# A change to a kernel

A Trainium2 kernel in Tile for eight cores. Each change is traced through the code before it is run; then its result is given, and at the end why.

## The inputs

From the reference program:

~~~python
kernel_name = 'mk_decoder_postln_d1_seqx_r2_c605c0'
~~~

The reference program's inputs, by name, type and shape, before any split over the cores:

~~~text
x: bfloat16 [8, 512, 512]
ctx_1024: bfloat16 [8, 120, 512]
L0_attn_Wq: bfloat16 [512, 512]
L0_attn_Wk: bfloat16 [512, 512]
L0_attn_Wv: bfloat16 [512, 512]
L0_attn_Wo: bfloat16 [512, 512]
L0_attn_bo: bfloat16 [512]
L0_xattn_Wq: bfloat16 [512, 512]
L0_xattn_bq: bfloat16 [512]
L0_xattn_Wk: bfloat16 [512, 512]
L0_xattn_bk: bfloat16 [512]
L0_xattn_Wv: bfloat16 [512, 512]
L0_xattn_bv: bfloat16 [512]
L0_xattn_Wo: bfloat16 [512, 512]
L0_xattn_bo: bfloat16 [512]
L0_ffn_Wq: bfloat16 [512, 512]
L0_ffn_keys: bfloat16 [4, 128, 2, 64]
L0_ffn_down_embed: bfloat16 [8192, 512]
L0_ffn_up_embed: bfloat16 [8192, 512]
L0_ffn_Wg: bfloat16 [2048, 512]
L0_ffn_Wu: bfloat16 [2048, 512]
L0_ffn_Wd: bfloat16 [512, 2048]
~~~

## The kernel

This version passes the check below.

~~~python
import numpy as np
import ml_dtypes
import concourse.bass as bass
import concourse.tile as tile
from concourse import mybir
BF = mybir.dt.bfloat16
F32 = mybir.dt.float32
U32 = mybir.dt.uint32
ACT = mybir.ActivationFunctionType
ALU = mybir.AluOpType
AX = mybir.AxisListType
N_CORES = 8
EPS = 1e-5
NG = 8
PLAN = [((0, 18), (18, 44), (66, 30), (62, 40)), ((8, 37), (45, 50), (105, 30), (106, 40)),
        ((35, 45), (85, 50), (145, 30), (150, 38)), ((75, 50), (130, 50), (180, 20), (190, 38))]
def input_shard_spec():
    cores = ("core_a", "core_b", "hbm")
    spec = {"x": (cores, None, None), "ctx_1024": (cores, None, None), "L0_ffn_Wd": (None, cores)}
    for n in ("L0_attn_Wq", "L0_attn_Wk", "L0_attn_Wv", "L0_attn_Wo", "L0_xattn_Wq", "L0_xattn_Wk", "L0_xattn_Wv",
              "L0_xattn_Wo", "L0_ffn_Wq", "L0_ffn_Wg", "L0_ffn_Wu"):
        spec[n] = (cores, None) if n in ("L0_ffn_Wg", "L0_ffn_Wu") else (("core_a", "core_b"), "hbm")
    return spec
def _consts():
    bf = ml_dtypes.bfloat16
    p = np.arange(128)
    ident = np.eye(128, dtype=np.float32)
    rotT = np.zeros((128, 128), np.float32)
    for j in range(64):
        rotT[2 * j + 1, 2 * j] = -1.0
        rotT[2 * j, 2 * j + 1] = 1.0
    sel = np.zeros((128, 4, 128), np.float32)
    for g in range(4):
        for c in range(4):
            sel[32 * g + c, c, :] = 1.0
    keep = np.where(p[None, :] >= p[:, None], 3.0e38, 0.0).astype(np.float32)
    inv = 1.0 / 10000.0 ** (np.arange(0, 32, 2, dtype=np.float32) / 32.0)
    ang = np.arange(512, dtype=np.float32)[None, :] * inv[(p % 32) // 2][:, None]
    cs = np.cos(ang).astype(np.float32)
    sn = np.sin(ang).astype(np.float32)
    mneg = np.where(p[:, None] >= p[None, :], 0.0, -320000.0).astype(np.float32)
    io8 = np.tile(np.arange(8, dtype=np.float32)[None, :], (128, 1))
    cb = np.concatenate([ident, rotT, sel.reshape(128, 512), keep, cs, mneg], axis=1).astype(bf)
    cf = np.concatenate([sn, io8], axis=1).astype(np.float32)
    return cb, cf
def kernel(tc: tile.TileContext, ins: dict, outs: list) -> None:
    nc = tc.nc
    V, S, G, T = nc.vector, nc.scalar, nc.gpsimd, nc.tensor
    out = outs[0]
    x_d = ins["x"][0]
    ctx_d = ins["ctx_1024"][0]
    cb_np, cf_np = _consts()
    cb_d = nc.inline_tensor(cb_np, "const_b")
    cf_d = nc.inline_tensor(cf_np, "const_f")
    from contextlib import ExitStack
    es = ExitStack()
    with es:
        const = es.enter_context(tc.sbuf_pool(name="const", bufs=1))
        wpool = es.enter_context(tc.sbuf_pool(name="w", bufs=1))
        work = es.enter_context(tc.sbuf_pool(name="work", bufs=2))
        ps_s = es.enter_context(tc.psum_pool(name="ps_s", bufs=4))
        ps_c = es.enter_context(tc.psum_pool(name="ps_c", bufs=2))
        ps_m = es.enter_context(tc.psum_pool(name="ps_m", bufs=1))
        ps_y = es.enter_context(tc.psum_pool(name="ps_y", bufs=1))
        dram = es.enter_context(tc.tile_pool(name="dram", bufs=1, space=bass.MemoryType.DRAM))
        table = dram.tile([8192, 1024], BF, name="table")
        stage_cm = tc.sbuf_pool(name="stage", bufs=1)
        stage = stage_cm.__enter__()
        GROUP = [list(range(8))]
        idt = const.tile([128, 128], BF, name="idt")
        nc.sync.dma_start(out=idt[:], in_=cb_d[:, 0:128])
        n1 = stage.tile([128, 4, 256], BF, name="n3", bufs=2)
        for a, wn in enumerate(("L0_attn_Wq", "L0_attn_Wk", "L0_attn_Wv", "L0_attn_Wo")):
            (nc.scalar if a % 2 == 0 else nc.sync).dma_start(out=n1[:, a, :], in_=ins[wn][:, :])
        x_b = const.tile([128, 4, 512], BF, name="x_b")
        nc.scalar.dma_start(out=x_b[:], in_=x_d.rearrange("(c p) d -> p c d", p=128))
        cb = const.tile([128, 1536], BF, name="cb")
        nc.sync.dma_start(out=cb[:, 128:1536], in_=cb_d[:, 128:1536])
        cf = const.tile([128, 520], F32, name="cf")
        nc.scalar.dma_start(out=cf[:], in_=cf_d[:, :])
        ident = idt[:]
        rotT = cb[:, 128:256]
        sel = cb[:, 256:768].rearrange("p (c n) -> p c n", c=4)
        keep = cb[:, 768:896]
        cosT = cb[:, 896:1408]
        sinT = cf[:, 0:512]
        mneg = cb[:, 1408:1536]
        id4 = const.tile([128, 128, 4], BF, name="id4")
        V.tensor_copy(id4[:], ident.unsqueeze(2).to_broadcast([128, 128, 4]))
        ident4 = id4[:]
        io8 = cf[:, 512:520]
        evac_n = [0]
        def evac(dst, src, scale=None):
            evac_n[0] += 1
            if scale is not None:
                S.activation(dst, src, ACT.Copy, scale=scale)
            elif evac_n[0] % 2:
                S.copy(dst, src)
            else:
                V.tensor_copy(dst, src)
        def gather_all(dst, src):
            with tc.collective(replica_groups=GROUP, shared_outs=[dst], sems=1) as cc:
                (recv,) = cc.sems
                cc.remote_dma_broadcast_einops(dst, src, remote_sem=recv, repeat="R p f -> S p R f")
                cc.wait_inc(recv, 16, acquire=[dst])
        def transpose_into(dst, srcs):
            n = srcs[0].shape[0]
            pt = ps_c.tile([128, 4, 128], BF, name="C")
            for k, src in enumerate(srcs):
                T.transpose(pt[:, k, 0:n], src, ident[0:n, 0:n])
            return pt[:, 0:len(srcs), 0:n]
        E1h = []
        for a in range(2):
            m1 = stage.tile([128, 4, 128], BF, name="m1", bufs=2)
            evac(m1[:], transpose_into(None, [n1[:, 2 * a + b, k * 128:(k + 1) * 128] for b in range(2) for k in range(2)]))
            E1 = (stage, wpool)[a].tile([128, 8, 512], BF, name="E1%d" % a)
            gather_all(E1[:], m1[:].rearrange("p j o -> p (j o)"))
            E1h.append(E1[:].rearrange("p (c h) (w k o) -> p w h k c o", h=2, w=2, k=2))
        def lhs_w(E, w, c, k):
            return E[:, w, k // 2, k % 2, c, :]
        def rhs_w(E, w, k):
            return E[:, w, k // 2, k % 2]
        xT = stage.tile([128, 4, 512], BF, name="xT")
        for c in range(4):
            evac(xT[:, c, :], transpose_into(None, [x_b[:, t, c * 128:(c + 1) * 128] for t in range(4)]).rearrange("p a b -> p (a b)"))
        n2 = stage.tile([128, 5, 256], BF, name="n2")
        for a, wn in enumerate(("L0_xattn_Wk", "L0_xattn_Wv", "L0_xattn_Wq", "L0_xattn_Wo", "L0_ffn_Wq")):
            nc.sync.dma_start(out=n2[:, a, :], in_=ins[wn][:, :])
        m2 = stage.tile([128, 10, 128], BF, name="m2")
        for js in ((0, 1, 2, 3), (4, 5, 6, 7), (8, 9)):
            evac(m2[:, js[0]:js[-1] + 1, :], transpose_into(None, [n2[:, j // 2, (j % 2) * 128:(j % 2 + 1) * 128] for j in js]))
        E2 = wpool.tile([128, 8, 1280], BF, name="E2")
        gather_all(E2[:], m2[:].rearrange("p j o -> p (j o)"))
        E2v = E2[:].rearrange("p (c h) (w k o) -> p w h k c o", h=2, w=5, k=2)
        pid = nc.sync.partition_id()
        tview = table[:, :].rearrange("(r p a j) d -> a p r (j d)", r=8, p=128, a=4)
        for a in range(4):
            tp, tn, tb = ((work, "P", 2), (work, "P", 2), (work, "P2", 1), (work, "act", 1))[a]
            tt = tp.tile([128, 2048], BF, name=tn, bufs=tb)
            tt = tt[:].rearrange("p (j d) -> p j d", j=2)
            for j, wn in enumerate(("L0_ffn_down_embed", "L0_ffn_up_embed")):
                src = ins[wn][bass.ds(pid * 1024, 1024), :].rearrange("(p a j) d -> a p j d", p=128, a=4)[a]
                nc.sync.dma_start(out=tt[:, :, j * 512:(j + 1) * 512], in_=src)
            gather_all(tview[a], tt.rearrange("p j d -> p (j d)"))
        brow = const.tile([128, 512], BF, name="brow")
        for g, wn in enumerate(("L0_attn_bo", "L0_xattn_bo", "L0_xattn_bv", "L0_xattn_bq")):
            nc.scalar.dma_start(out=brow[32 * g:32 * g + 1, :], in_=ins[wn][:].unsqueeze(0))
        def ones(g, n=128):
            return sel[32 * g:32 * g + 1, 0, 0:n]
        bk = const.tile([128, 4], BF, name="bk")
        with nc.allow_non_contiguous_dma("small bias"):
            nc.scalar.dma_start(out=bk[:], in_=ins["L0_xattn_bk"][:].rearrange("(c p) -> p c", p=128))
        SC2 = float(32 ** -0.5)
        kT = const.tile([128, 4, 512], BF, name="kT")
        qT_all = const.tile([128, 4, 512], BF, name="qT_all")
        v_a = const.tile([128, 4, 16, 33], BF, name="v_a")
        G.memset(v_a[:], 1.0)
        m_bufs = []
        for n in range(2):
            mb = const.tile([128, 128], BF, name="m_sb%d" % n)
            G.memset(mb[:], 0.0)
            m_bufs.append(mb)
        def rsqrt(dst, var):
            ve = work.tile([128, 1], F32, name="ve")
            V.tensor_scalar(ve[:], var, EPS, None, ALU.add)
            yi = work.tile([128, 1], U32, name="yi")
            V.tensor_scalar(yi[:], ve[:].bitcast(U32), -0.5, 1597463007.0, ALU.mult, ALU.add)
            cur = yi[:].bitcast(F32)
            a = work.tile([128, 1], F32, name="nra")
            b = work.tile([128, 1], F32, name="nrb")
            for n in range(2):
                V.scalar_tensor_tensor(a[:], cur, ve[:], cur, ALU.mult, ALU.mult)
                V.tensor_scalar(b[:], a[:], -0.5, 1.5, ALU.mult, ALU.add)
                if n < 1:
                    nx = work.tile([128, 1], F32, name="nrc")
                    V.tensor_tensor(nx[:], cur, b[:], ALU.mult)
                    cur = nx[:]
                else:
                    V.tensor_tensor(dst, cur, b[:], ALU.mult)
        def layernorm_stats(y):
            st = work.tile([128, 6], F32, name="st")
            V.bn_stats(st[:], y)
            ag = work.tile([128, 2], F32, name="ag")
            V.bn_aggr(ag[:], st[:])
            rs = work.tile([128, 1], F32, name="rs")
            rsqrt(rs[:], ag[:, 1:2])
            nm = work.tile([128, 1], F32, name="nm")
            V.scalar_tensor_tensor(nm[:], ag[:, 0:1], -1.0, rs[:], ALU.mult, ALU.mult)
            return ag, rs, nm
        def attention(i, qT, keys, vals, nkt, kp, masked_tile):
            self_attn = kp == 128
            ps, pn = (ps_m, "mm") if self_attn else (ps_c, "C")
            m_sb = m_bufs[0 if self_attn else 1]
            m_v = m_sb[:].rearrange("p (g c) -> p g c", g=4)
            if self_attn:
                nk = nkt * 128
                for c in range(4):
                    sp = [ps_s.tile([128, 512], F32, name="S") for g in range(4)]
                    for g in range(4):
                        T.matmul(sp[g][:, 0:nk], lhsT=qT[32 * g:32 * g + 32, c, :],
                                 rhs=keys[32 * g:32 * g + 32, c, 0:nk], start=True, stop=False)
                    for g in range(4):
                        T.matmul(sp[g][:, nk - 128:nk], lhsT=ident, rhs=mneg, start=False, stop=True)
                        V.tensor_reduce(m_v[:, g, c:c + 1], sp[g][:, 0:nk], AX.X, ALU.max, negate=True)
                    yield
                    yield
            else:
                for gp2 in range(2):
                    sp = [ps_c.tile([128, 512], F32, name="C") for j in range(2)]
                    sv = [s[:].rearrange("p (c k) -> p c k", c=4)[:, :, 0:kp] for s in sp]
                    for c in range(4):
                        for j in range(2):
                            g = gp2 * 2 + j
                            T.matmul(sv[j][:, c, :], lhsT=qT[32 * g:32 * g + 32, c, :],
                                     rhs=keys[32 * g:32 * g + 32, c, 0:kp], start=(c == 0 or not masked_tile), stop=not masked_tile)
                    if masked_tile:
                        for j in range(2):
                            T.matmul(sv[j], lhsT=ident, rhs=mneg[:, 0:kp].unsqueeze(1).to_broadcast([128, 4, kp]),
                                     start=False, stop=True)
                    for j in range(2):
                        V.tensor_reduce(m_v[:, 2 * gp2 + j, 0:4], sv[j], AX.X, ALU.max, negate=True)
                    yield
            mp = ps.tile([128, 4, 128], BF, name=pn)
            T.transpose(mp[:, 0, :], m_sb[:], ident)
            mT = work.tile([128, 128], BF, name="mT")
            V.tensor_copy(mT[:], mp[:, 0, :])
            o_sb = work.tile([128, 512], BF, name="o_sb")
            yield
            def normalize(ov, h0):
                rc = work.tile([128, 8], F32, name="rc")
                V.reciprocal(rc[:], ov[:, :, 32])
                V.tensor_tensor(o_sb[:, h0 * 32:h0 * 32 + 256].rearrange("p (h e) -> p h e", h=8), ov[:, :, 0:32],
                                rc[:].unsqueeze(2).to_broadcast([128, 8, 32]), ALU.mult)
            if self_attn:
                for c in range(4):
                    Pt = work.tile([128, 2048], BF, name="P", bufs=2)
                    P = Pt[:, 0:4 * nk].rearrange("p (g k q) -> p g k q", g=4, k=nkt)
                    sp = [ps_s.tile([128, 512], F32, name="S") for g in range(4)]
                    for kt in range(nkt):
                        for g in range(4):
                            r = slice(32 * g, 32 * g + 32)
                            T.matmul(sp[g][:, kt * 128:(kt + 1) * 128], lhsT=keys[r, c, kt * 128:(kt + 1) * 128],
                                     rhs=qT[r, c, :], start=(kt == 0), stop=False)
                    for kt in range(nkt):
                        for g in range(4):
                            r = slice(32 * g, 32 * g + 32)
                            T.matmul(sp[g][:, kt * 128:(kt + 1) * 128], lhsT=sel[r, c, :],
                                     rhs=mT[r, :], start=False, stop=(kt == nkt - 1))
                    for g in range(4):
                        S.activation(P[:, g].rearrange("p k q -> p (k q)"), sp[g][:, 0:nk], ACT.Exp, scale=1.0 / 32.0)
                    yield
                    yield
                    pm = P[:, :, nkt - 1, :]
                    V.tensor_tensor(pm, pm, keep.unsqueeze(1).to_broadcast([128, 4, 128]), ALU.min)
                    if c % 2 == 0:
                        o = ps_m.tile([128, 512], F32, name="mm")
                        ov = o[:, 0:264].rearrange("p (h e) -> p h e", h=8)
                    for g in range(4):
                        for kt in range(nkt):
                            T.matmul(ov[:, (c % 2) * 4 + g, :], lhsT=P[:, g, kt, :], rhs=vals[:, kt, 4 * c + g, :],
                                     start=(kt == 0), stop=(kt == nkt - 1))
                    if c % 2 == 1:
                        normalize(ov, 8 * (c // 2))
                        yield
            else:
                Pt = work.tile([128, 2048], BF, name="P2", bufs=1)
                P = Pt[0:kp].rearrange("p (h q) -> p h q", h=16)
                for gp2 in range(2):
                    sp = [ps_c.tile([128, 512], F32, name="C") for j in range(2)]
                    for c in range(4):
                        for j in range(2):
                            g = gp2 * 2 + j
                            r = slice(32 * g, 32 * g + 32)
                            T.matmul(sp[j][0:kp, c * 128:(c + 1) * 128], lhsT=keys[r, c, 0:kp], rhs=qT[r, c, :],
                                     start=(c == 0), stop=False)
                    for c in range(4):
                        for j in range(2):
                            g = gp2 * 2 + j
                            r = slice(32 * g, 32 * g + 32)
                            T.matmul(sp[j][0:kp, c * 128:(c + 1) * 128], lhsT=sel[r, c, 0:kp], rhs=mT[r, :],
                                     start=False, stop=(c == 3))
                    pd = P.rearrange("p (c g) q -> p g c q", g=4)
                    for j in range(2):
                        S.activation(pd[:, 2 * gp2 + j], sp[j][0:kp, :].rearrange("p (c q) -> p c q", c=4), ACT.Exp, scale=SC2)
                    yield
                if masked_tile:
                    V.tensor_tensor(P, P, keep[0:kp, :].unsqueeze(1).to_broadcast([kp, 16, 128]), ALU.min)
                for hf in range(2):
                    o = ps_c.tile([128, 512], F32, name="C")
                    ov = o[:, 0:264].rearrange("p (h e) -> p h e", h=8)
                    for hh in range(8):
                        T.matmul(ov[:, hh, :], lhsT=P[:, hf * 8 + hh, :], rhs=vals[0:kp, 0, hf * 8 + hh, :],
                                 start=True, stop=True)
                    normalize(ov, 8 * hf)
                yield
            return transpose4(o_sb[:], "oT", ps, pn)
        def transpose4(src, name, ps, pn):
            pt = ps.tile([128, 4, 128], BF, name=pn)
            for c in range(4):
                T.transpose(pt[:, c, :], src[:, c * 128:(c + 1) * 128], ident)
            dst = work.tile([128, 4, 128], BF, name=name, bufs={"hT": 3, "oT": 2}.get(name, 1))
            S.copy(dst[:], pt[:])
            return dst
        ctx_b = stage.tile([128, 512], BF, name="ctx_b")
        nc.sync.dma_start(out=ctx_b[0:120, :], in_=ctx_d)
        k2T = const.tile([128, 4, 120], BF, name="k2T")
        v2 = const.tile([128, 1, 16, 33], BF, name="v2")
        G.memset(v2[:], 1.0)
        kn = stage.tile([128, 2, 4, 64], BF, name="kn")
        for p in range(2):
            nc.sync.dma_start(out=kn[:, p], in_=ins["L0_ffn_keys"][:, :, p, :].rearrange("h k n -> k h n"))
        keysT = const.tile([128, 2, 2, 128], BF, name="keysT")
        def prep_cross():
            ctxT = stage.tile([128, 4, 120], BF, name="ctxT")
            V.tensor_copy(ctxT[:], transpose_into(None, [ctx_b[0:120, c * 128:(c + 1) * 128] for c in range(4)]))
            pk = ps_c.tile([128, 512], F32, name="C")
            pkv = pk[:].rearrange("p (c k) -> p c k", c=4)
            for c in range(4):
                for i in range(4):
                    T.matmul(pkv[:, c, 0:120], lhsT=lhs_w(E2v, 0, c, i), rhs=ctxT[:, i, :],
                             start=(i == 0), stop=(i == 3))
            V.tensor_tensor(k2T[:], pkv[:, :, 0:120], bk[:].unsqueeze(2).to_broadcast([128, 4, 120]), ALU.add)
            pv = ps_c.tile([128, 512], F32, name="C")
            for i in range(4):
                T.matmul(pv[0:120, :], lhsT=ctxT[:, i, :], rhs=rhs_w(E2v, 1, i), start=(i == 0), stop=False)
            T.matmul(pv[0:120, :], lhsT=ones(2, 120), rhs=brow[64:65, :], start=False, stop=True)
            S.copy(v2[0:120, 0, :, 0:32], pv[0:120, :].rearrange("p (h e) -> p h e", h=16))
        def prep_route():
            V.tensor_copy(keysT[:].rearrange("p a b k -> p (a b) k"), transpose_into(None, [
                kn[:, p, 2 * hh:2 * hh + 2, :].rearrange("k r n -> k (r n)") for p in range(2) for hh in range(2)]))
        def qkv():
            for c in range(4):
                for w, dst in ((0, qT_all), (1, kT)):
                    pq = ps_s.tile([128, 512], F32, name="S")
                    for k in range(4):
                        T.matmul(pq[:], lhsT=lhs_w(E1h[0], w, c, k), rhs=xT[:, k, :], start=(k == 0), stop=(k == 3))
                    qb = stage.tile([128, 512], BF, name="qb", bufs=2)
                    S.copy(qb[:], pq[:])
                    pr = ps_c.tile([128, 512], F32, name="C")
                    T.matmul(pr[:], lhsT=rotT, rhs=qb[:], start=True, stop=True)
                    t1 = stage.tile([128, 512], BF, name="t1", bufs=2)
                    t2 = stage.tile([128, 512], BF, name="t2", bufs=2)
                    V.tensor_tensor(t1[:], qb[:], cosT, ALU.mult)
                    V.tensor_tensor(t2[:], pr[:], sinT, ALU.mult)
                    V.tensor_tensor(dst[:, c, :], t1[:], t2[:], ALU.add)
            for i in range(4):
                pv = ps_s.tile([128, 512], F32, name="S")
                for k in range(4):
                    T.matmul(pv[:], lhsT=xT[:, k, i * 128:(i + 1) * 128], rhs=rhs_w(E1h[1], 0, k), start=(k == 0), stop=(k == 3))
                S.copy(v_a[:, i, :, 0:32], pv[:].rearrange("p (h e) -> p h e", h=16))
        def out_proj_ln(oT, WT, g, resid_b, resid, nm_):
            ps, pn = (ps_m, "mm") if nm_ == "x1" else (ps_c, "C")
            py = ps.tile([128, 512], F32, name=pn)
            T.matmul(py[:], lhsT=ones(g), rhs=brow[32 * g:32 * g + 1, :], start=True, stop=False)
            if resid_b is not None:
                T.matmul(py[:], lhsT=ident, rhs=resid_b, start=False, stop=False)
            for c in range(4):
                T.matmul(py[:], lhsT=oT[:, c, :], rhs=WT(c), start=False, stop=(c == 3))
            if resid is not None:
                y = work.tile([128, 512], F32, name="y", bufs=1)
                V.tensor_tensor(y[:], py[:], resid[:], ALU.add)
            else:
                y = py
            yield
            ag, rs, nm = layernorm_stats(y[:])
            xnb = work.tile([128, 512], BF, name=nm_ + "b", bufs=3 if nm_ == "x2" else 2)
            S.activation(xnb[:], y[:], ACT.Identity, bias=nm[:], scale=rs[:])
            xn = work.tile([128, 512], F32, name=nm_, bufs=1 if nm_ == "x2" else 2)
            if nm_ == "x2":
                V.tensor_scalar(xn[:], y[:], ag[:, 0:1], rs[:], ALU.subtract, ALU.mult)
            else:
                S.activation(xn[:], y[:], ACT.Identity, bias=nm[:], scale=rs[:])
            yield
            return xn, xnb
        def self_block(i):
            oT = yield from attention(i, qT_all[:, :, i * 128:(i + 1) * 128], kT, v_a, i + 1, 128, True)
            yield
            st[i]["x1"] = yield from out_proj_ln(oT, lambda c: rhs_w(E1h[1], 1, c), 0, x_b[:, i, :], None, "x1")
        def cross_block(i):
            x1, x1b = st[i]["x1"]
            x1T = transpose4(x1b[:], "x1T", ps_c, "C")
            yield
            pq = ps_c.tile([128, 512], F32, name="C")
            for c in range(4):
                for k in range(4):
                    T.matmul(pq[:, c * 128:(c + 1) * 128], lhsT=lhs_w(E2v, 2, c, k),
                             rhs=x1T[:, k, :], start=(c == 0 and k == 0), stop=False)
            for c in range(4):
                T.matmul(pq[:, c * 128:(c + 1) * 128], lhsT=brow[96:97, c * 128:(c + 1) * 128], rhs=ones(3), start=False, stop=(c == 3))
            q2 = work.tile([128, 4, 128], BF, name="q2", bufs=1)
            S.copy(q2[:], pq[:].rearrange("p (c t) -> p c t", c=4))
            yield
            oT = yield from attention(i, q2, k2T, v2, 1, 120, i == 0)
            yield
            st[i]["x2"] = yield from out_proj_ln(oT, lambda c: rhs_w(E2v, 3, c), 1, None, x1, "x2")
        def route(i):
            x2, x2b = st[i]["x2"]
            x2lo = work.tile([128, 512], BF, name="x2lo", bufs=3)
            V.tensor_tensor(x2lo[:], x2[:], x2b[:], ALU.subtract)
            hT = transpose4(x2b[:], "hT", ps_c, "C")
            lT = transpose4(x2lo[:], "lT", ps_c, "C")
            st[i]["hT"] = hT
            yield
            pq = ps_c.tile([128, 512], F32, name="C")
            for c in range(4):
                for k in range(4):
                    for n, src in ((0, hT), (1, lT)):
                        T.matmul(pq[:, c * 128:(c + 1) * 128], lhsT=lhs_w(E2v, 4, c, k),
                                 rhs=src[:, k, :], start=(k == 0 and n == 0), stop=(k == 3 and n == 1))
            qh = work.tile([128, 512], BF, name="qh", bufs=1)
            S.copy(qh[:], pq[:])
            ql = work.tile([128, 512], BF, name="ql", bufs=1)
            V.tensor_tensor(ql[:], pq[:], qh[:], ALU.subtract)
            yield
            sm = [ps_c.tile([128, 512], F32, name="C") for r in range(2)]
            for p in range(2):
                for hh in range(2):
                    c = 2 * p + hh
                    for n, q in ((0, qh), (1, ql)):
                        for r in range(2):
                            rr = slice(64 * r, 64 * r + 64)
                            T.matmul(sm[r][:, c * 128:(c + 1) * 128], lhsT=q[rr, c * 128:(c + 1) * 128],
                                     rhs=keysT[rr, p, hh, :], start=(n == 0), stop=(n == 1))
            sv = work.tile([128, 2, 4, 8], F32, name="sv")
            si = work.tile([128, 2, 4, 8], U32, name="si")
            for p in range(2):
                for h in range(4):
                    hh, r = h // 2, h % 2
                    src = sm[r][:, (2 * p + hh) * 128:(2 * p + hh + 1) * 128]
                    V.max(sv[:, p, h, :], src)
                    V.max_index(si[:, p, h, :], sv[:, p, h, :], src)
                yield
            yield
            alls = work.tile([128, 4, 8, 8], F32, name="alls", bufs=1)
            V.tensor_tensor(alls[:], sv[:, 0].unsqueeze(3).to_broadcast([128, 4, 8, 8]),
                            sv[:, 1].unsqueeze(2).to_broadcast([128, 4, 8, 8]), ALU.add)
            ts = work.tile([128, 4, 8], F32, name="ts")
            tp = work.tile([128, 4, 8], U32, name="tp")
            for h in range(4):
                a = alls[:, h].rearrange("p a b -> p (a b)")
                V.max(ts[:, h, :], a)
                V.max_index(tp[:, h, :], ts[:, h, :], a)
            yield
            eq = work.tile([128, 32, 8], F32, name="eq", bufs=1)
            cc = [None, None]
            for n in range(2):
                pi = work.tile([128, 32], U32, name="pi%d" % n)
                if n == 0:
                    V.tensor_scalar(pi[:], tp[:].rearrange("p a b -> p (a b)"), 3, None, ALU.logical_shift_right)
                else:
                    V.tensor_scalar(pi[:], tp[:].rearrange("p a b -> p (a b)"), 7, None, ALU.bitwise_and)
                V.tensor_tensor(eq[:], pi[:].unsqueeze(2).to_broadcast([128, 32, 8]),
                                io8.unsqueeze(1).to_broadcast([128, 32, 8]), ALU.is_equal)
                V.tensor_tensor(eq[:].rearrange("p (h k) i -> p h k i", h=4), eq[:].rearrange("p (h k) i -> p h k i", h=4),
                                si[:, n].unsqueeze(2).to_broadcast([128, 4, 8, 8]), ALU.mult)
                ci = work.tile([128, 32], F32, name="ci%d" % n)
                V.tensor_reduce(ci[:], eq[:], AX.X, ALU.add)
                cc[n] = ci
            ef = work.tile([128, 32], F32, name="ef")
            V.scalar_tensor_tensor(ef[:], cc[0][:], 128.0, cc[1][:], ALU.mult, ALU.add)
            ei = work.tile([128, 32], U32, name="ei")
            V.tensor_scalar(ei[:], ef[:], 8191.0, None, ALU.min)
            d = work.tile([128, 4, 8], F32, name="d")
            V.tensor_tensor(d[:], ts[:], ts[:, :, 0:1].to_broadcast([128, 4, 8]), ALU.subtract)
            S.activation(d[:], d[:], ACT.Exp)
            dn = work.tile([128, 4], F32, name="dn")
            V.tensor_reduce(dn[:], d[:], AX.X, ALU.add)
            V.reciprocal(dn[:], dn[:])
            pw = work.tile([128, 4, 8], F32, name="pw")
            V.scalar_tensor_tensor(pw[:], d[:], 0.5, dn[:].unsqueeze(2).to_broadcast([128, 4, 8]), ALU.mult, ALU.mult)
            st[i]["r"] = (x2b, ei, pw, x2lo)
            yield
        def experts(i):
            x2b, ei, pw, x2lo = st[i]["r"]
            y = ps_y.tile([128, 512], F32, name="Y")
            T.matmul(y[:], lhsT=ident, rhs=x2b[:], start=True, stop=False)
            T.matmul(y[:], lhsT=ident, rhs=x2lo[:], start=False, stop=False)
            w = work.tile([128, 32], F32, name="wdot")
            cf_ = work.tile([128, 32], BF, name="coef")
            pwf = pw[:].rearrange("p h k -> p (h k)")
            for h in range(8):
                if h == (6, 6, 6, 4)[i]:
                    act = st[i]["act"]
                    for f in range(16):
                        T.matmul(y[:], lhsT=act[:, f, :], rhs=E3[:, f // 2, 2048 + (f % 2) * 512:2048 + (f % 2) * 512 + 512],
                                 start=False, stop=False)
                rows = []
                for k in range(0, 4, 2):
                    s = h * 4 + k
                    gt = gp.tile([128, 2, 1024], BF, name="gt")
                    for n in range(2):
                        off = bass.IndirectOffsetOnAxis(ap=ei[:, s + n:s + n + 1], axis=0)
                        G.indirect_dma_start(out=gt[:, n, :], out_offset=None, in_=table[:, :], in_offset=off)
                        rows.append(gt[:, n, 512:1024])
                    junk = work.tile([128, 2, 512], BF, name="junk")
                    V.tensor_tensor(junk[:], gt[:, :, 0:512], x2b[:].unsqueeze(1).to_broadcast([128, 2, 512]), ALU.mult)
                    for n in range(2):
                        S.activation(junk[:, n], junk[:, n], ACT.Copy, accum_out=w[:, s + n:s + n + 1])
                hs = slice(h * 4, h * 4 + 4)
                t8 = work.tile([128, 4], F32, name="t8")
                S.activation(t8[:], w[:, hs], ACT.Tanh, scale=0.5)
                V.scalar_tensor_tensor(t8[:], t8[:], 1.0, w[:, hs], ALU.add, ALU.mult)
                V.tensor_tensor(cf_[:, hs], t8[:], pwf[:, hs], ALU.mult)
                dg = work.tile([128, 128, 4], BF, name="dg", bufs=2)
                V.tensor_tensor(dg[:], ident4, cf_[:, hs].unsqueeze(1).to_broadcast([128, 128, 4]), ALU.mult)
                for k in range(4):
                    T.matmul(y[:], lhsT=dg[:, :, k], rhs=rows[k], start=False, stop=(h == 7 and k == 3))
                yield
            st[i]["y"] = y
        def mlp(i):
            hT = st[i]["hT"]
            act = work.tile([128, 2048], BF, name="act", bufs=1)
            act = act[:].rearrange("p (f t) -> p f t", f=16)
            for fb in range(4):
                gu = [ps_s.tile([128, 512], F32, name="S") for j in range(2)]
                for j in range(2):
                    for f in range(4):
                        ff = fb * 4 + f
                        for k in range(4):
                            T.matmul(gu[j][:, f * 128:(f + 1) * 128], lhsT=E3[:, ff // 2, j * 1024 + k * 256 + (ff % 2) * 128:j * 1024 + k * 256 + (ff % 2) * 128 + 128],
                                     rhs=hT[:, k, :], start=(k == 0), stop=(k == 3))
                th = work.tile([128, 512], F32, name="th", bufs=1)
                S.activation(th[:], gu[0][:], ACT.Tanh, scale=0.5)
                V.scalar_tensor_tensor(th[:], th[:], 1.0, gu[0][:], ALU.add, ALU.mult)
                V.tensor_tensor(act[:, fb * 4:fb * 4 + 4, :].rearrange("p f t -> p (f t)"), th[:], gu[1][:], ALU.mult)
                yield
            st[i]["act"] = act
        def finish(i):
            y = st[i]["y"]
            ag, rs, nm = layernorm_stats(y[:])
            mine = work.tile([128, 512], BF, name="mine")
            S.activation(mine[:], y[:], ACT.Identity, bias=nm[:], scale=rs[:])
            every = gp.tile([128, 8, 512], BF, name="every", bufs=1)
            with tc.collective(replica_groups=[list(range(8))], shared_outs=[every[:]], sems=1) as cc:
                (recv,) = cc.sems
                cc.remote_dma_broadcast_einops(every[:], mine[:], remote_sem=recv, repeat="R p f -> S p R f")
                cc.wait_inc(recv, 16, acquire=[every[:]])
            for r in range(0, 8, 2):
                (nc.sync if r % 4 == 0 else nc.scalar if i == 3 else nc.sync).dma_start(
                    out=out[r:r + 2, i * 128:(i + 1) * 128, :].rearrange("r p d -> p r d"), in_=every[:, r:r + 2, :])
        st = [{} for _ in range(4)]
        def seq(*gens):
            for g in gens:
                yield from g
        def merge(streams):
            live = [[r, g, t, d / n] for r, g, t, d, n in streams]
            while live:
                cur = min((e for e in live if e[0]()), key=lambda e: e[2])
                try:
                    next(cur[1])
                    cur[2] += cur[3]
                except StopIteration:
                    live.remove(cur)
        def lazy(fn, i):
            yield from fn(i)
        qkv()
        m3 = stage.tile([128, 3072], BF, name="m3")
        for j, wn in enumerate(("L0_ffn_Wg", "L0_ffn_Wu")):
            n3 = stage.tile([128, 2, 512], BF, name="n3", bufs=2)
            nc.scalar.dma_start(out=n3[:], in_=ins[wn].rearrange("(h p) i -> p h i", p=128))
            for h in range(2):
                dst = m3[:, j * 1024:(j + 1) * 1024].rearrange("p (k h o) -> p h k o", k=4, h=2)[:, h]
                evac(dst, transpose_into(None, [n3[:, h, k * 128:(k + 1) * 128] for k in range(4)]))
        n4 = stage.tile([128, 4, 256], BF, name="n3", bufs=2)
        nc.scalar.dma_start(out=n4[:], in_=ins["L0_ffn_Wd"].rearrange("(c p) f -> p c f", p=128))
        for h in range(2):
            evac(m3[:, 2048 + h * 512:2048 + (h + 1) * 512].rearrange("p (c d) -> p c d", c=4),
                 transpose_into(None, [n4[:, c, h * 128:(h + 1) * 128] for c in range(4)]), 0.5)
        E3 = wpool.tile([128, 8, 3072], BF, name="E3")
        gather_all(E3[:], m3[:])
        prep_cross()
        prep_route()
        stage_cm.__exit__(None, None, None)
        gp = es.enter_context(tc.sbuf_pool(name="gath", bufs=NG, reuse_waits="tile"))
        def has(i, key):
            return lambda: key in st[i]
        def ex_fin(i):
            yield from experts(i)
            finish(i)
        streams = []
        for i in range(4):
            (a, b), (c, d), (e, f), (g, h) = PLAN[i]
            streams.append((lambda: True, self_block(i), a, b, 22))
            streams.append((has(i, "x1"), seq(lazy(cross_block, i), lazy(route, i)), c, d, 18))
            streams.append((has(i, "hT"), mlp(i), e, f, 4))
            streams.append((lambda i=i: "r" in st[i] and "act" in st[i] and (i == 0 or "y" in st[i - 1]), ex_fin(i), g, h, 8))
        merge(streams)
~~~

## The check

Each version is built for the chip and then run in the instruction-level simulator with its race detector on. The run must end, and the outputs must be finite and agree with the reference within bounds. A version can fail by a data race, a semaphore race, a deadlock, NaN or inf, wrong values, a read of memory that it has not written, or a refusal by the build. The simulator fills memory that was never written with NaN and refuses most reads of bytes that still belong to an earlier tile. Tile gives a tile its slot at its first write; tiles of one tag take their slots in the order in which the code first writes them, while other ready work may be reordered; a deadlock over slots is found when the kernel is built.

## Change 1, to the kernel above

~~~diff
--- before.py
+++ after.py
@@ -12,8 +12,8 @@
 N_CORES = 8
 EPS = 1e-5
 NG = 8
-PLAN = [((0, 18), (18, 44), (66, 30), (62, 40)), ((8, 37), (45, 50), (105, 30), (106, 40)),
-        ((35, 45), (85, 50), (145, 30), (150, 38)), ((75, 50), (130, 50), (180, 20), (190, 38))]
+PLAN = [((0, 14), (14, 26), (70, 30), (50, 40)), ((14, 30), (45, 45), (105, 30), (92, 40)),
+        ((30, 35), (75, 45), (140, 30), (132, 38)), ((50, 40), (105, 45), (165, 20), (172, 38))]
 def input_shard_spec():
     cores = ("core_a", "core_b", "hbm")
     spec = {"x": (cores, None, None), "ctx_1024": (cores, None, None), "L0_ffn_Wd": (None, cores)}
~~~

### Trace

1. One hunk: the eight start/length pairs in `PLAN` change. No instruction, shape, tag, bank or semaphore is altered. `merge` reads the pairs, so the order in which the generators write code changes. Slot tags are affected ("act", "C", "mm", "ei", "x2b", "hT" and others), and so are the two shared `m_bufs`.

2. Stream lengths. Self yields 8+1+10+1+2 = 22. Cross plus route yields 11+7 = 18, with `hT` set on call 12 and `r` on call 18. mlp yields 4 and sets `act` on call 5. Experts yields 8, then `finish` runs in the same call that sets "y". The divisors 22, 18, 4 and 8 agree.

3. Do two self blocks mix in `m_bufs[0]`? It is a fixed tile written on calls 1-8 and transposed on call 9. Block 0 uses t=0..5.1, block 1 14..24.9, block 2 30..42.7, block 3 50..64.5. These are disjoint. `m_bufs[1]` is written on cross calls 3-4 and transposed on call 5. Cross 0 is there at 16.9..19.8, cross 1 at 50..55, cross 2 at 80..85, cross 3 at 110..115. No maxima are overwritten.

4. Does "mm" (one slot) invert? Block 1 holds `py` from call 21 (41.3) to call 22 (42.64); block 2 makes `mp` at 42.73. Block 2's call 22 is at 63.4; block 3's `mp` is at 64.5. Both are ordered, the first narrowly. `o_sb` and `oT` have two slots; the lifetimes of `o_sb` (31.7-39.9, 50.7-60.2, 73.6-84.5 for self 1 to 3; 62.5-65 and 92.5-95 for cross 1 and 2) never need a third, and each `oT` is last read one call after the `o_sb` it comes from.

5. Tag "C" has two slots. Cross/route 1 runs 45..90 and 2 runs 75..120, both at step 2.5. At 77.5 route 1 writes both `sm` tiles and reads p=0; cross 2 then writes `pq` before route 1's p=1 reads at 80. Is this a cycle? `V.max(sv[:, p, h, :], src)` needs only `sm` and an `sv` already allocated, nothing of cross 2. So the reads can go first, free the slots, and let `pq` in. Routes 2 and 3 repeat this at 107.5..110. The old plan had the same shape: route 0 at 49.8 and 52.2 with cross 1's `sp` at 50.56 between.

6. Tags carried into the experts. `act` 0 is set at 100, so experts 0, planned from 50, is written as a burst there. Experts 1 bursts at 135, experts 2 at 170, experts 3 at 185. `ei` and `pw` (two slots): route 2 writes at 117.5 after experts 0, route 3 at 147.5 after experts 1. "x2b" (three): tile 3 at 130, after the last use of tile 0 near 100. "x2lo" and "hT": tile 3 at 132.5, also after their readers. `x1` (two): tile 3 at 88.2, tile 1 last read at 67.5. All close.

7. "act" has one slot. mlp 1 starts at 105 after experts 0; mlp 2 at 140 after experts 1. mlp 3 starts at 165, but `act` 2 is read only in the burst at 170. Previously the read came at 150+6·4.75 = 178.5 and mlp 3 at 180. So this is a new inversion: the first write `V.tensor_tensor(act[:, fb * 4:fb * 4 + 4, :]...` of mlp 3 precedes, in code, the readers that free its slot.

8. Does that close a cycle? While blocked, mlp 3 holds two "S" tiles and the single `th`. Experts 2 uses `y`, `gt`, `junk`, `wdot`, `coef`, `t8`, `dg`, `x2b`, `x2lo`, `ei`, `pw` and E3, none behind mlp 3 in any tag. Its Y slot waits on `finish(1)`, written near 135. All self blocks ended by 90, so nothing else wants "S". The four writes of `act` 2 are at 140, 147.5, 155 and 162.5, all before 165. Other ready Vector work may pass the blocked write, so experts 2 reaches h=6, `act` 2 is freed and mlp 3 resumes. The tie at 170 goes to mlp 2, then experts 2, both earlier in the list than mlp 3. No cycle.

9. Could mlp 3 overwrite `act` 2 too early? The tiles are separate `work.tile` calls; the slot passes only after all accessors, including readers written later. Experts 2 reads `st[2]["act"]`, its own tile. No stale values.

10. Gates hold: each cross needs `x1`, each mlp `hT`, each experts block `r`, `act` and the previous "y", so Y tiles and `finish` collectives stay in order 0..3. Nothing starves, since self streams are always ready.

11. Forecast: a pass. The riskiest access is mlp 3's first `act` write; the closing line is `act = st[i]["act"]` in experts 2, whose matmuls depend on nothing of mlp 3. The remaining risk is a slot deadlock at build.

Verdict before the run: it passes the check (chance of passing: 70 in 100).

### Result

The version passed the check.

## Why change 1 passed

A near version deadlocked:

~~~text
concourse.bass_interp.DeadlockException: Deadlock detected!
Tile th_3865 (needed by I-3866, InstActivation from kernel.py::523) is waiting for a slot of tag 'th' (without tag= or offset=, a tile's tag is its name) of pool 'work' (bufs=1); all of that tag's slots are held by th_3827.
Tile Y_4291 (needed by I-4292, InstMatmult from kernel.py::476) is waiting for a slot of tag 'Y' (without tag= or offset=, a tile's tag is its name) of pool 'ps_y' (bufs=1); all of that tag's slots are held by Y_3907.
[cut]
~~~

From that version to this one:

~~~diff
--- before.py
+++ after.py
@@ -13,6 +13,6 @@
 EPS = 1e-5
 NG = 8
-PLAN = [((0, 18), (18, 30), (75, 30), (49, 25)), ((12, 30), (45, 40), (115, 30), (90, 30)),
-        ((35, 35), (75, 40), (145, 30), (125, 30)), ((60, 45), (108, 40), (165, 20), (160, 38))]
+PLAN = [((0, 14), (14, 26), (70, 30), (50, 40)), ((14, 30), (45, 45), (105, 30), (92, 40)),
+        ((30, 35), (75, 45), (140, 30), (132, 38)), ((50, 40), (105, 45), (165, 20), (172, 38))]
 def input_shard_spec():
     cores = ("core_a", "core_b", "hbm")
~~~

The easiest place to break is where mlp 2 meets mlp 3, because `th` and `act` each have `bufs=1`.

In the passing plan mlp 2 starts at 140 in steps of 7.5, so its quarters are written at 140, 147.5, 155 and 162.5. mlp 3 begins at 165. Its first `act` write must wait for act 2's slot while holding `th`, but by then nothing of act 2 still needs `th`. The tie at 170 goes to mlp 2, then to experts 2, which reads act 2 and frees the slot. The pair `(140, 30)` for mlp 2 against `(165, 20)` keeps this right.

In the near version mlp 2 has `(145, 30)`, so its quarters fall at 145, 152.5, 160 and 167.5. mlp 3's first quarter at 165 comes before mlp 2's last. The numbers in the message fit: one quarter takes 38 of them (two `gu` tiles, 32 matmuls, `th` and three operations), so th_3827 and th_3865 are one quarter apart, and between th_3865 and Y_3907 there is room for its three operations and one more quarter, mlp 3's second at 170. So th_3827 is mlp 3's first and th_3865 mlp 2's fourth. The printed part of the message does not name `act`; that wait follows from its `bufs=1`. mlp 3 holds `th` and waits for `act`; act 2 cannot be released without its fourth quarter, which waits for `th`. Y_3907 is experts 2's, stuck behind act 2, and Y_4291 experts 3's.

The rule is from the check's statement: tiles of one tag are first written in code order. The message shows the held slots.

On a chip. No chip run of this version is shown, and a pass in the simulator leaves that open.

The trace in hindsight. The forecast was right. Step 8 decided it: the four act 2 writes end at 162.5, before mlp 3 takes `th` at 165. Its "two "S" tiles" is one too many: the last reader of `gu[0]` is the `V.scalar_tensor_tensor` on `th`, which needs no `act` slot, so that quarter, once blocked, keeps only `gu[1]` and `th`.

Step 1, "the eight start/length pairs": `PLAN` holds sixteen pairs, and fifteen of them change; only mlp 1's `(105, 30)` stays.

Step 5, "Routes 2 and 3 repeat this at 107.5..110": the pair there is route 2 and cross 3; route 3 takes its `sm` tiles at 137.5.

Step 10, "Nothing starves, since self streams are always ready": self 3, the last, ends at 90. After that the cross, mlp and experts gates supply the ready streams.

Step 11 names `act = st[i]["act"]` as the closing line. The near version's deadlock shows that experts 2 using nothing of mlp 3 directly is not enough; act 2 must also be complete, which step 8 had checked for this version.

The pass settles the open doubt over a slot deadlock at build.

To carry over. When a schedule table reorders generators that share one-slot tags, compute when the earlier generator writes its last piece. It must precede the later generator's first piece if that piece can hold one tag, which the earlier generator's last piece still needs, while waiting for another, which cannot be released without that last piece.
